# A change to a kernel

A Trainium2 kernel in raw Bass. Each change is traced through the code before it is run; then its result is given, and at the end why.

## The inputs

From the reference program:

~~~python
kernel_name = 'mk_vit_tower_d2_tok_img1024_r4_2260fc'
~~~

The reference program's inputs, by name, type and shape:

~~~text
x: float32 [64, 3, 96, 96]
L0_tok_ln1_w: float32 [768]
L0_tok_W: float32 [256, 768]
L0_tok_ln2_w: float32 [256]
L0_attn_w_qkv: float32 [256, 3072]
L0_attn_reattn_w: float32 [16, 16]
L0_attn_ln_gamma: float32 [16]
L0_attn_ln_beta: float32 [16]
L0_attn_w_out: float32 [1024, 256]
L0_attn_b_out: float32 [256]
L0_ffn_W_in: float32 [2040, 256]
L0_ffn_b_in: float32 [2040]
L0_ffn_W_out: float32 [256, 2040]
L1_attn_w_in: float32 [768, 256]
L1_attn_b_in: float32 [768]
L1_attn_w_out: float32 [256, 256]
L1_attn_b_out: float32 [256]
L1_ffn_gate_w: float32 [256, 16]
L1_ffn_gate_b: float32 [16]
L1_ffn_w1: float32 [16, 256, 352]
L1_ffn_b1: float32 [16, 352]
L1_ffn_w3: float32 [16, 256, 352]
L1_ffn_b3: float32 [16, 352]
L1_ffn_w2: float32 [16, 352, 256]
L1_ffn_b2: float32 [16, 256]
L1_ffn_sw1: float32 [256, 704]
L1_ffn_sb1: float32 [704]
L1_ffn_sw3: float32 [256, 704]
L1_ffn_sb3: float32 [704]
L1_ffn_sw2: float32 [704, 256]
L1_ffn_sb2: float32 [256]
~~~

## The kernel

This version passes the check below. Parts that the changes do not touch are left out, as marked.

~~~python
from contextlib import ExitStack
import numpy as np
import concourse.bass as bass
from concourse import mybir
F32 = mybir.dt.float32
BF16 = mybir.dt.bfloat16
I32 = mybir.dt.int32
U32 = mybir.dt.uint32
ALU = mybir.AluOpType
ACT = mybir.ActivationFunctionType
X = mybir.AxisListType.X
B, L, D = 64, 36, 256
T = B * L
PD = 768
KP = PD // 128
IB = 8
NB = B // IB
TB = IB * L
TT = 96
NT = TB // TT
PAIRS = IB // 2
PT = 2 * L
SLOT = 64
SP2 = SLOT + L
DC = D // 128
H = 16
# ... lines 27 to 30 left out
NG = (L + IG - 1) // IG
LAST = L - (NG - 1) * IG
TREES, NODES = 8, 256
FC = TREES * 2
E_, INTER = 16, 352
SH = 704
SC = (SH + 127) // 128
IC = (INTER + 127) // 128
SLOTS = T * 2
# ... lines 40 to 45 stand in the diff
        out[name] = (at, width)
        at += width
    return out, at
COLS, CW = layout([("ident", 128), ("ones", 128), ("pair", PT), ("own", 2), ("query", IG),
# ... lines 50 to 54 left out
        at, w = COLS[name]
# ... lines 56 to 68 left out
    put("iota", np.tile(np.arange(E_), (128, 1)))
# ... lines 70 to 88 left out
def program(nc, dram, out_dram):
    ctx = ExitStack()
    with ctx:
        def sb(name, shape, dt=F32):
            return ctx.enter_context(nc.sbuf_tensor(name, shape, dt))
        def semaphore(name):
# ... lines 95 to 97 left out
        slot_x = nc.dram_tensor("slot_x", [TILES * 128, D], F32, kind="Internal").ap()
# ... lines 99 to 105 stand in the diff
        def C(name, parts=128):
            at, w = COLS[name]
            return const[0:parts, at:at + w]
        phase1(nc, dram, bank, oh, gate, rank, load, const, C, spill_h, spill_x, slot_x, semaphore)
        phase2(nc, dram, out_dram, bank, oh, gate, rank, load, const, C, spill_h, spill_x, slot_x, slot_y, semaphore)
def wait_apart(eng, sem, value, passed):
    eng.wait_ge(sem, value)
    eng.sem_inc(passed, 1)
class Signal:
    def __init__(self, sem, per, start=0):
        self.sem, self.per, self.start = sem, per, start
    def at(self, rnd, k):
        return rnd * self.per + (self.start + k)
def phase1(nc, dram, bank, oh, gate, rank, load, const, C, spill_h, spill_x, slot_x, semaphore):
    ctx = ExitStack()
    with ctx:
        def sb(name, shape, dt=F32):
            return ctx.enter_context(nc.sbuf_tensor(name, shape, dt))
        def sig(name, per=1, start=0):
            return Signal(semaphore(name), per, start)
# ... lines 126 to 135 left out
        w_gate = sb("w_gate", [128, DC, E_])
        b_gate = sb("b_gate", [TT, E_])
# ... lines 138 to 156 left out
        patch = sb("patch", [TT, NT, PD])
# ... lines 158 to 162 left out
        hM = sb("hM", [TT, NT, D])
        xA = sb("xA", [TT, NT, D])
        xTA = sb("xTA", [128, DC, TB])
# ... lines 166 to 178 left out
        stB = sb("stB", [TT, NT, 6])
        stH = sb("stH", [TT, NT, 6])
        mvH = sb("mvH", [TT, NT, 2])
        rsH = sb("rsH", [TT, 2, NT])
        mvB = sb("mvB", [TT, NT, 2])
        rsB = sb("rsB", [TT, 2, NT])
        hB = sb("hB", [TT, NT, D])
        xB = sb("xB", [TT, NT, D])
        xTB = sb("xTB", [128, DC, TB])
# ... lines 188 to 199 left out
        e1 = soft[0:SP2, :].rearrange("q (h l) -> q h l", h=H)
# ... lines 201 to 213 stand in the diff
        dve_passed = semaphore("dve_passed")
# ... lines 215 to 220 left out
        patch_turned = sig("patch_turned", KP)
# ... lines 222 to 231 left out
        xH_ready = sig("xH_ready", NT)
# ... lines 233 to 235 left out
        qk_ready = sig("qk_ready", 2 * QC)
# ... lines 237 to 243 stand in the diff
        sc_turned = sig("sc_turned", PAIRS)
        sm_steps = sig("sm_steps", 5 * PAIRS)
        exp_done = sig("exp_done", PAIRS)
# ... lines 247 to 250 left out
        att_ready = sig("att_ready", 2 * PAIRS)
        av_done = sig("av_done", 2 * PAIRS)
        av_ready = sig("av_ready", 2 * PAIRS)
        out0_done = sig("out0_done", 2)
        out0_T = sig("out0_T", 2)
        out0_turned = sig("out0_turned", 1)
        hM_ready = sig("hM_ready", NT)
        statsH = sig("statsH", 2 * NT)
        rstdH = sig("rstdH", 2)
        hB_ready = sig("hB_ready", 3 * NT)
        statsB = sig("statsB", 2 * 2 * NT)
        rstdB = sig("rstdB", 2 * 2)
        xB_ready = sig("xB_ready", 2 * NT)
        xB_turned = sig("xB_turned", 3)
        xTB_ready = sig("xTB_ready", 2 * 3)
# ... lines 266 to 283 left out
        o1_ready = sig("o1_ready", PAIRS)
        sh_done = sig("sh_done", 2 * SC)
        sh_tanh = sig("sh_tanh", SC)
# ... lines 287 to 300 stand in the diff
            (w_in1[:, :, :], dram["w_in1"]), (w_out1[:, :, :], dram["w_out1"]), (w_sh1[:, :, :], dram["w_sh1"]),
            (w_sh3[:, :, :], dram["w_sh3"]), (w_sh2[:, :, :], dram["w_sh2"]), (w_gate[:, :, :], dram["w_gate"]),
            (b_gate[:, :], dram["b_gate"].partition_broadcast(TT)), (g_ln1[:, :], dram["g_ln1"]),
# ... lines 304 to 308 left out
            (wx[:, :], dram["wx"]),
# ... lines 310 to 332 stand in the diff
        @block.sync
        def _(sp):
            sp.sem_inc(spilled_h.sem, 16)
            sp.sem_inc(spilled_x.sem, 16)
            for dst, src in loads:
                sp.dma_start(dst, src).then_inc(weights_in, 16)
            sp.wait_ge(made, 1)
            for t in range(TILES):
# ... lines 341 to 347 stand in the diff
                    sp.dma_start(spill_x[bass.ds(r * TB, TB), :].rearrange("(j p) d -> p j d", p=TT),
                                 xB[:, :, :]).then_inc(spilled_x.sem, 16)
                if s == "shN":
                    sp.wait_ge(hB_ready.sem, hB_ready.at(r, 3 * NT))
                    sp.dma_start(spill_h[bass.ds(r * TB, TB), :].rearrange("(j p) d -> p j d", p=TT),
                                 hout).then_inc(spilled_h.sem, 16)
# ... lines 354 to 358 left out
        def _(pool):
# ... lines 360 to 366 left out
            def steps(s, r):
                if s == "patch":
                    wait_apart(pool, patch_stats.sem, patch_stats.at(r, 3 * NT), pool_passed)
                    inverse_root(rsA[:, 1, :], rsA[:, 0, :], mvA[:, :, 1], patch_rstd, r, 0, 1e-5)
# ... lines 371 to 377 stand in the diff
                    p = int(s[1:])
                    wait_apart(pool, mixvar.sem, mixvar.at(r, p + 1), pool_passed)
                    nc.gpsimd.tensor_scalar(var[:, 1, :], var[:, 0, :], 1.0 / H, 1e-3,
                                            ALU.mult, ALU.add).then_inc(mix_rstd.sem, 1)
                    pool.wait_ge(mix_rstd.sem, mix_rstd.at(r, 3 * p + 1))
                    nc.gpsimd.tensor_tensor(var[:, 2, :], var[:, 1, :], minus[0:PT, 0:L], ALU.pow).then_inc(mix_rstd.sem, 1)
                    pool.wait_ge(mix_rstd.sem, mix_rstd.at(r, 3 * p + 2))
                    nc.gpsimd.tensor_tensor(own[:, :, :], var[:, 2, :].unsqueeze(1).to_broadcast([PT, 2, L]),
                                            C("own", PT).unsqueeze(2).to_broadcast([PT, 2, L]),
                                            ALU.mult).then_inc(mix_rstd.sem, 1)
                for g, name in enumerate(["outN", "leafN", "o1N"]):
                    if s == name:
                        st, rs, mv, done, k = (statsH, rsH, mvH, rstdH, 0) if g == 0 else (statsB, rsB, mvB, rstdB, g - 1)
                        wait_apart(pool, st.sem, st.at(r, 2 * NT * (k + 1)), pool_passed)
                        inverse_root(rs[:, 1, :], rs[:, 0, :], mv[:, :, 1], done, r, 2 * k, 1e-5)
            rounds(pool, steps)
        @block.scalar
        def _(act):
            def copy(dst, src, sem, **kw):
                nc.scalar.activation(dst, src, ACT.Identity, **kw).then_inc(sem.sem, 1)
            act.wait_ge(weights_in, WEIGHTS)
            act.wait_ge(made, SETUP)
            def turn_in(xT, turned, ready, r, k):
                act.wait_ge(turned.sem, turned.at(r, k + 1))
                for m in range(DC):
                    copy(xT[:, m, :], bank[(0 if xT is xTA else 5) + m][:, 0:TB], ready)
            def glueB(r, g, bias):
                for m in range(DC):
                    act.wait_ge(projB.sem, projB.at(r, 2 * g + m + 1))
                    if bias is None:
                        copy(yTB[:, m, :], bank[5 + m][:, 0:TB], projB_T)
                    else:
                        copy(yTB[:, m, :], bank[5 + m][:, 0:TB], projB_T, bias=bias[:, m:m + 1])
            def steps(s, r):
# ... lines 412 to 447 left out
                if s[0] == "z" and s != f"z{FC}":
# ... lines 449 to 452 left out
                    copy(zb[:, c % 2, :], bank[5 + c % 2][:, 0:TB], z_half, scale=0.5, bias=b_tree2[:, c:c + 1])
                    act.wait_ge(z_half.sem, z_half.at(r, c + 1))
                    nc.scalar.activation(th[:, c % 2, :], zb[:, c % 2, :], ACT.Tanh).then_inc(z_tanh.sem, 1)
                if s == "leafP1":
                    glueB(r, 0, None)
                if s == "leafX":
                    turn_in(xTB, xB_turned, xTB_ready, r, 1)
                if s == "q1a":
                    for c in (0, 1):
                        act.wait_ge(qkv1_done.sem, qkv1_done.at(r, c + 1))
                        copy(q1[:, c, :], bank[5 + c % 2][:, 0:TB], q1_ready, scale=0.25, bias=b_q1[:, c:c + 1])
                if s == "q1b":
# ... lines 465 to 473 left out
                if s[:2] == "s1":
                    p = int(s[3:])
                    act.wait_ge(sm1_steps.sem, sm1_steps.at(r, 8 * p + 4))
                    nc.scalar.activation(e1, e1, ACT.Exp).then_inc(exp1_done.sem, 1)
                if s == "o1P":
                    glueB(r, 1, b_out1)
                if s == "o1X":
                    turn_in(xTB, xB_turned, xTB_ready, r, 2)
                if s[:2] == "sh" and s[2:].isdigit():
                    c = int(s[2:])
                    n = min(128, SH - 128 * c)
                    act.wait_ge(sh_done.sem, sh_done.at(r, 2 * c + 1))
                    if c >= 2:
                        act.wait_ge(sh_up.sem, sh_up.at(r, c - 1))
                    else:
                        act.wait_ge(leaf_ready.sem, leaf_ready.at(r, FC))
# ... lines 490 to 499 stand in the diff
        @block.tensor
        def _(pe):
            def project(dst, weight, x, cols, chunks, sig_, rows=None):
                for k in range(chunks):
                    n = 128 if rows is None else min(128, rows - 128 * k)
                    last = nc.tensor.matmul(dst, weight[0:n, k, cols], x[0:n, k, :], start=k == 0, stop=k == chunks - 1)
# ... lines 506 to 512 left out
            def turn_back(x, b0, turned):
                for j in range(NT):
                    for m in range(DC):
                        last = nc.tensor.transpose(bank[b0 + m][:, j * TT:(j + 1) * TT],
                                                   x[:, j, m * 128:(m + 1) * 128], ident[0:TT, 0:TT])
                last.then_inc(turned.sem, 1)
# ... lines 519 to 526 left out
            def path(r, c):
# ... lines 528 to 530 left out
                nc.tensor.matmul(bank[7][:, 0:TB], toward[:, (c % 2) * 128:(c % 2 + 1) * 128], dec[:, :],
                                 start=True, stop=True).then_inc(path_done.sem, 1)
            def steps(s, r):
                if s == "turnp":
                    for j in range(NT):
                        pe.wait_ge(patch_norm.sem, patch_norm.at(r, j + 1))
                    for k in range(KP):
                        if k >= 2:
                            pe.wait_ge(patch_T.sem, patch_T.at(r, k - 1))
                        for j in range(NT):
                            last = nc.tensor.transpose(bank[k % 2][:, j * TT:(j + 1) * TT],
# ... lines 542 to 560 left out
                if s == "vsum":
                    pe.wait_ge(xsum_ready.sem, xsum_ready.at(r, 1))
                    for c in range(QC):
                        for k in range(DC):
                            last = nc.tensor.matmul(bank[2][:, c * IB:(c + 1) * IB],
# ... lines 566 to 584 stand in the diff
                    for h in range(H):
                        row = slice(64 * (h % 2), 64 * (h % 2) + 64)
                        for m in range(2):
                            t = slice(p * PT + m * L, p * PT + (m + 1) * L)
                            last = nc.tensor.matmul(bank[h % 2][SLOT * m:SLOT * m + L, (h // 2) * L:(h // 2 + 1) * L],
                                                    qk[row, QC + h // 2, t], qk[row, h // 2, t], start=True, stop=True)
                    last.then_inc(sc_done.sem, 1)
                if s[0] == "T":
                    pe.wait_ge(sc_ready.sem, sc_ready.at(r, 2 * p + 2))
                    for c in range(NG):
                        w = IG if c < NG - 1 else LAST
                        last = nc.tensor.transpose(bank[2][0:H * w, c * SP2:(c + 1) * SP2],
                                                   sc[:, c * IG:c * IG + w, :].rearrange("q i h -> q (i h)"),
# ... lines 598 to 604 stand in the diff
                        dst = bank[3][0:PT, c * 128:(c + 1) * 128] if c < NG - 1 else bank[4][0:PT, 0:H * w]
                        mat = mix8[0:H * w, 0:w, :].rearrange("p i g -> p (i g)")
                        last = nc.tensor.matmul(dst, prob[0:H * w, c, :], mat, start=True, stop=True)
# ... lines 608 to 617 stand in the diff
                if s == "outP":
                    pe.wait_ge(av_ready.sem, av_ready.at(r, 2 * PAIRS))
                    for m in range(DC):
                        project(bank[m][:, 0:TB], w_out0, wide, slice(m * 128, (m + 1) * 128), QC, out0_done)
                if s == "outT":
                    pe.wait_ge(out0_T.sem, out0_T.at(r, 2))
                    turn_out(yTA, 0, out0_turned)
                if s == "outX":
                    if not isinstance(r, int):
                        pe.wait_ge(hB_ready.sem, hB_ready.at(r - 1, 3 * NT))
                    pe.wait_ge(xH_ready.sem, xH_ready.at(r, NT))
                    turn_back(xA, 5, xB_turned)
                if s[0] == "z" and s != f"z{FC}":
                    c = int(s[1:])
                    if c == 0:
                        pe.wait_ge(xTB_ready.sem, xTB_ready.at(r, 2))
                    if c >= 2:
                        pe.wait_ge(z_half.sem, z_half.at(r, c - 1))
                    project(bank[5 + c % 2][:, 0:TB], w_tree, xTB, slice(c * 128, (c + 1) * 128), DC, z_done)
                    if c:
                        path(r, c - 1)
                if s == f"z{FC}":
# ... lines 640 to 690 left out
                if s[:2] == "sh" and s[2:].isdigit():
# ... lines 692 to 695 left out
                    else:
                        pe.wait_ge(xTB_ready.sem, xTB_ready.at(r, 6))
                    project(bank[5][0:n, 0:TB], w_sh1, xTB, slice(c * 128, c * 128 + n), DC, sh_done)
# ... lines 699 to 716 stand in the diff
                        project(bank[5 + m][:, 0:TB], w_sh2, up, slice(m * 128, (m + 1) * 128), SC, projB, rows=SH)
                if s == "shT":
# ... lines 719 to 721 left out
        def _(dve):
# ... lines 723 to 748 left out
            def stats(src, st, mv, j, sig_, r, k):
                v.bn_stats(st, src).then_inc(sig_.sem, 1)
                wait_apart(dve, sig_.sem, sig_.at(r, k + 1), dve_passed)
                v.bn_aggr(mv[:, j, :], st).then_inc(sig_.sem, 1)
            def norm(dst, src, mv, rs, j, sig_):
                v.tensor_scalar(dst, src, mv[:, j, 0:1], rs[:, 1, j:j + 1], ALU.subtract, ALU.mult).then_inc(sig_.sem, 1)
            def add(r, dst, old, base, turned, tk, sem):
                dve.wait_ge(turned.sem, turned.at(r, tk))
# ... lines 757 to 766 stand in the diff
                    norm(x[:, j, :], src[:, j, :], mv, rs, j, x_ready)
            def steps(s, r):
                if s == "patch":
# ... lines 770 to 779 left out
                if s == "ln2":
                    dve.wait_ge(emb_turned.sem, emb_turned.at(r, 1))
                    dve.wait_ge(patch_norm.sem, patch_norm.at(r, NT))
# ... lines 783 to 788 stand in the diff
                    for j in range(NT):
                        norm(hA[:, j, :], bank[j // 2][0:TT, (j % 2) * D:(j % 2 + 1) * D], mvA, rsA, j, emb_steps)
                    for j in range(NT):
                        dve.wait_ge(emb_steps.sem, emb_steps.at(r, j + 1))
                        v.tensor_tensor(hA[:, j, :], hA[:, j, :], g_ln2[:, :], ALU.mult).then_inc(emb_steps.sem, 1)
                    for j in range(NT):
                        dve.wait_ge(emb_steps.sem, emb_steps.at(r, NT + j + 1))
                        v.tensor_tensor(hA[:, j, :], hA[:, j, :], pos[:, j, :], ALU.add).then_inc(emb_steps.sem, 1)
# ... lines 797 to 802 stand in the diff
                        norm(xA[:, j, :], hA[:, j, :], mvA, rsA, j, xA_ready)
                if s == "qk0":
                    dve.wait_ge(xTA_ready.sem, xTA_ready.at(r, 2))
                    v.tensor_reduce(xsum[:, :, :], xTA[:, :, :].rearrange("p c (m l) -> p c m l", m=IB), X,
                                    ALU.add).then_inc(xsum_ready.sem, 1)
                if s == "vsum":
# ... lines 809 to 820 stand in the diff
# ... lines 821 to 832 left out
                    v.reciprocal(pmax[:, 2], pmax[:, 1]).then_inc(sm_steps.sem, 1)
                    dve.wait_ge(sm_steps.sem, sm_steps.at(r, k + 4))
                    v.tensor_tensor(pv, pv, pmax[:, 2].unsqueeze(3).to_broadcast([128, NG, 2, L]),
                                    ALU.mult).then_inc(sm_steps.sem, 1)
# ... lines 837 to 842 stand in the diff
                        src = bank[3 + part][0:PT, 0:n * H].rearrange("q (i g) -> q g i", g=H)
                        v.tensor_tensor(att[:, :, :, i0:i1], src.unsqueeze(2).to_broadcast([PT, H, 2, n]),
                                        own[:, :, i0:i1].unsqueeze(1).to_broadcast([PT, H, 2, n]),
                                        ALU.mult).then_inc(att_ready.sem, 1)
                if s[0] == "W":
                    for half in range(2):
# ... lines 849 to 859 stand in the diff
# ... lines 860 to 870 left out
                    if c < FC:
# ... lines 872 to 875 left out
                        v.scalar_tensor_tensor(zb[:, c % 2, :], th[:, c % 2, :], 1.0, zb[:, c % 2, :],
# ... lines 877 to 884 stand in the diff
                    for b in range(2):
                        src = bank[5 + b][0:SP2, 0:8 * L].rearrange("q (h l) -> q h l", l=L)
                        v.tensor_reduce(m1[:, 0, 8 * b:8 * b + 8], src, X, ALU.max).then_inc(sm1_steps.sem, 1)
                    dve.wait_ge(sm1_steps.sem, sm1_steps.at(r, 8 * p + 2))
                    for b in range(2):
                        src = bank[5 + b][0:SP2, 0:8 * L].rearrange("q (h l) -> q h l", l=L)
# ... lines 891 to 893 left out
                if s[:2] == "r1":
# ... lines 895 to 900 left out
                    for b in range(2):
                        bb = slice(8 * b, 8 * b + 8)
                        dst = r1[:, :, :].rearrange("q (c b a) d -> q b c a d", c=2, b=2)[:, b]
                        v.tensor_tensor(dst, m1[:, 1, bb].rearrange("q (c a) -> q c a", c=2).unsqueeze(3).to_broadcast([SP2, 2, 4, 16]),
                                        m1[:, 2, bb].rearrange("q (c a) -> q c a", c=2).unsqueeze(3).to_broadcast([SP2, 2, 4, 16]),
                                        ALU.mult).then_inc(sm1_steps.sem, 1)
                    dve.wait_ge(r1_turned.sem, r1_turned.at(r, p + 1))
                    dve.wait_ge(v1_ready.sem, v1_ready.at(r, 2))
                    tok = slice(p * PT, (p + 1) * PT)
                    v.tensor_tensor(o1[:, :, tok], v1[:, :, tok], bank[7][:, 0:2 * PT].rearrange("q (c t) -> q c t", c=DC),
# ... lines 911 to 917 stand in the diff
                    dve.wait_ge(sh_half.sem, sh_half.at(r, c + 1))
                    dve.wait_ge(sh_tanh.sem, sh_tanh.at(r, c + 1))
                    v.scalar_tensor_tensor(zb[0:nn, c % 2, :], th[0:nn, c % 2, :], 1.0, zb[0:nn, c % 2, :],
                                           ALU.add, ALU.mult).then_inc(sh_silu.sem, 1)
                    dve.wait_ge(sh_silu.sem, sh_silu.at(r, c + 1))
                    dve.wait_ge(sh_done.sem, sh_done.at(r, 2 * c + 2))
                    if c == SC - 1:
# ... lines 925 to 980 stand in the diff
    with ctx:
        def sb(name, shape, dt=F32):
            return ctx.enter_context(nc.sbuf_tensor(name, shape, dt))
# ... lines 984 to 987 left out
        back = sb("back", [TT, 2 * GT, D])
# ... lines 989 to 1047 left out
        turned = bank[0][:, 0:D]
# ... lines 1049 to 1093 left out
            nc.tensor.matmul(bank[0][0:E_, 0:128], load[:, :], C("ones", TT), start=True, stop=True).then_inc(counted, 1)
# ... lines 1095 to 1153 left out
        def _(dve):
# ... lines 1155 to 1204 left out
            for g in range(GT):
                if g % 4 == 0:
                    dve.wait_ge(gathered[g // 4], 16 * 8)
# ... lines 1208 to 1214 stand in the diff
    from concourse.bass_utils import run_bass_kernel_spmd
# ... lines 1216 to 1232 left out
    sh2 = np.zeros((SC * 128, D), f)
# ... lines 1234 to 1266 left out
~~~

## The check

Each version is built for the chip and then run in the instruction-level simulator with its race detector on. The run must end, and the outputs must be finite and agree with the reference within bounds. A version can fail by a data race, a semaphore race, a deadlock, NaN or inf, wrong values, a read of memory that it has not written, or a refusal by the build. The simulator fills memory that was never written with NaN and refuses most reads of bytes that still belong to an earlier tile.

## Change 1, to the kernel above

~~~diff
--- before.py
+++ after.py
@@ -40,6 +40,8 @@
 TILES = (SLOTS + E_ * 127) // 128
 GT = T // TT
 SETUP = 27
+LOOKED_UP = 2 * NT + 7
+RT_STEPS = LOOKED_UP + 7
 def layout(parts):
     at, out = 0, {}
     for name, width in parts:
@@ -99,7 +101,7 @@
         slot_y = nc.dram_tensor("slot_y", [TILES * 128, D], F32, kind="Internal").ap()
         bank = [ctx.enter_context(nc.psum_tensor(f"bank{i}", [128, 512], F32)) for i in range(8)]
         oh = sb("oh", [TT, 2, GT, E_])
-        gate = sb("gate", [TT, GT, 2])
+        gate = sb("gate", [TT, 2, GT])
         rank = sb("rank", [TT, 2, GT])
         load = sb("load", [TT, E_])
         const = sb("const", [128, CW])
@@ -201,13 +203,14 @@
         yTB = soft[:, :].rearrange("p (c t) -> p c t", c=DC)
         m1 = sb("m1", [SP2, 3, H])
         r1 = sb("r1", [SP2, H, 16])
-        lg = sb("lg", [TT, 2, E_])
-        top = sb("top", [TT, 8])
-        topi = sb("topi", [TT, 8], U32)
-        topf = sb("topf", [TT, 2])
-        gsum = sb("gsum", [TT, 4])
-        both = sb("both", [TT, E_])
-        rk = sb("rk", [TT, 2, E_])
+        lg = sb("lg", [TT, NT, E_])
+        ex = sb("ex", [TT, NT, E_])
+        top = sb("top", [TT, NT, 8])
+        topi = sb("topi", [TT, NT, 8], U32)
+        topf = sb("topf", [TT, NT, 2])
+        gsum = sb("gsum", [TT, 4, NT])
+        both = sb("both", [TT, NT, E_])
+        pick = r1[0:TT, :, :].rearrange("q h d -> q (h d)")[:, 0:2 * NT * E_].rearrange("q (b j e) -> q b j e", b=2, j=NT)
         zero = up[:, SC - 1, 0:D]
         weights_in = semaphore("weights_in")
         pe_passed = semaphore("pe_passed")
@@ -237,7 +240,7 @@
         xsum_ready = sig("xsum_ready", 1)
         vsum_done = sig("vsum_done", 1)
         vbias_ready = sig("vbias_ready", 1)
-        v_done = sig("v_done", PAIRS)
+        v_done = sig("v_done", 2 * PAIRS)
         v_ready = sig("v_ready", 2 * PAIRS)
         sc_done = sig("sc_done", PAIRS)
         sc_ready = sig("sc_ready", 2 * PAIRS)
@@ -287,14 +290,14 @@
         sh_half = sig("sh_half", SC)
         sh_silu = sig("sh_silu", SC)
         sh_up = sig("sh_up", SC)
-        lg_done = sig("lg_done", NT)
-        rt_steps = sig("rt_steps", 14 * NT)
-        rt_exp = sig("rt_exp", NT)
-        rank_done = sig("rank_done", NT)
+        lg_done = sig("lg_done", 1)
+        rt_steps = sig("rt_steps", RT_STEPS)
+        rt_exp = sig("rt_exp", 1)
+        rank_done = sig("rank_done", 1)
         spilled_h = sig("spilled_h", 16, 16)
         spilled_x = sig("spilled_x", 16, 16)
         zeroed = semaphore("zeroed")
-        ranked = sig("ranked", 2 * NT)
+        ranked = sig("ranked", 4 + NT)
         loads = [
             (const[:, :], dram["const"]), (w_tok[:, :, :], dram["w_tok"]), (w_qkv[:, :, :], dram["w_qkv"]),
             (w_out0[:, :, :], dram["w_out0"]), (w_tree[:, :, :], dram["w_tree"]), (w_leaf[:, :, :], dram["w_leaf"]),
@@ -310,23 +313,29 @@
         ]
         WEIGHTS = 16 * len(loads)
         ident = C("ident")
-        A_STEPS = (["patch", "turnp", "embed", "turne", "ln2", "xA", "qk0", "qk1", "qk2", "qk3", "vsum", "S0", "V0", "T0"]
-                   + ["M0", "S1", "W0", "V1", "T1", "M1", "S2", "W1", "V2", "T2", "M2", "S3", "W2", "V3", "T3", "M3", "W3"]
-                   + ["outP", "outT", "outN", "outX"])
-        B_STEPS = ([f"z{c}" for c in range(FC + 1)] + ["leafP0", "leafP1", "leafT", "leafN", "leafX", "q1a", "q1b", "q1c"]
-                   + ["s1_0", "r1_0", "s1_1", "r1_1", "s1_2", "r1_2", "s1_3", "r1_3", "o1P", "o1T", "o1N", "o1X"]
-                   + [f"sh{c}" for c in range(SC)] + ["rt0", "rt1", "rt2", "shP", "shT", "shN"])
-        MIXED = """patch turnp embed z0 z1 turne z2 z3 z4 ln2 z5 z6 z7 z8 xA z9 z10 qk0 z11 qk1 z12 qk2 z13 z14 qk3 z15 vsum
-            z16 S0 V0 T0 leafP0 M0 S1 leafP1 leafT W0 V1 T1 leafN M1 S2 leafX q1a q1b q1c W1 V2 T2 s1_0 M2 S3 r1_0 s1_1
-            W2 V3 T3 r1_1 s1_2 M3 r1_2 s1_3 W3 r1_3 outP o1P o1T outT o1N outN o1X sh0 sh1 sh2 sh3 sh4 sh5 rt0 rt1 rt2
-            shP shT shN outX""".split()
+        A_STEPS = """turnp embed turne ln2 ln3 ln4 xA qk0 qk1 qk2 qk3 vsum S0 T0 V0 M0 S1 T1 N0 W0 M1 V1 S2 T2 N1 W1 M2
+            V2 S3 T3 N2 W2 M3 V3 N3 W3 outP outT outN outM outX""".split()
+        B_STEPS = ([f"z{c}" for c in range(FC + 1)] + """leafP0 leafP1 leafT leafN leafM leafX q1a q1b q1c s1_0 r1_0 s1_1
+            r1_1 s1_2 r1_2 s1_3 r1_3 o1P o1T o1N o1M o1X sh0 lg sh1 sh2 sh3 rk sh4 sh5 shP shT shN""".split())
+        MIXED = """turnp embed z0 z1 turne ln2 z2 z3 z4 ln3 z5 z6 ln4 z7 z8 xA z9 z10 qk0 z11 qk1 z12 qk2 z13 z14 qk3 z15 vsum
+            z16 S0 leafP0 T0 V0 leafP1 M0 leafT S1 leafN T1 N0 leafM leafX W0 M1 V1 q1a q1b q1c S2 T2 s1_0 N1 W1 M2 V2
+            r1_0 s1_1 S3 T3 r1_1 s1_2 N2 W2 M3 V3 r1_2 s1_3 r1_3 o1P o1T o1N N3 o1M W3 o1X outP sh0 outT lg outN sh1 sh2
+            outM sh3 rk patch sh4 sh5 outX shP shT shN""".split()
         assert [s for s in MIXED if s in A_STEPS] == A_STEPS and [s for s in MIXED if s in B_STEPS] == B_STEPS
         def rounds(eng, steps):
+            def both_threads(r, last):
+                for s in MIXED:
+                    if s != "patch":
+                        steps(s, r if s in A_STEPS else r - 1)
+                    elif not last:
+                        steps(s, r + 1)
+            steps("patch", 0)
             for s in A_STEPS:
                 steps(s, 0)
-            with eng.Fori(1, NB) as i:
-                for s in MIXED:
-                    steps(s, i if s in A_STEPS else i - 1)
+            steps("patch", 1)
+            with eng.Fori(1, NB - 1) as i:
+                both_threads(i, False)
+            both_threads(NB - 1, True)
             for s in B_STEPS:
                 steps(s, NB - 1)
         block = ctx.enter_context(nc.Block())
@@ -341,7 +350,8 @@
                 sp.dma_start(slot_x[t * 128:(t + 1) * 128, :], zero).then_inc(zeroed, 16)
             def steps(s, r):
                 if s == "patch":
-                    sp.wait_ge(patch_turned.sem, patch_turned.at(r, 0))
+                    if not isinstance(r, int) or r:
+                        sp.wait_ge(patch_turned.sem, patch_turned.at(r - 1, KP))
                     sp.dma_start(patch[:, :, :], dram["patches"][bass.ds(r * TT, TT), :, :]).then_inc(patch_in.sem, 16)
                 if s == "o1X":
                     sp.wait_ge(xB_ready.sem, xB_ready.at(r, 2 * NT))
@@ -371,7 +381,7 @@
                 if s == "ln2":
                     wait_apart(pool, emb_stats.sem, emb_stats.at(r, 2 * NT), pool_passed)
                     inverse_root(rsA[:, 1, :], rsA[:, 0, :], mvA[:, :, 1], emb_rstd, r, 0, 1e-5)
-                if s == "ln2":
+                if s == "ln3":
                     wait_apart(pool, statsA.sem, statsA.at(r, 2 * NT), pool_passed)
                     inverse_root(rsA[:, 1, :], rsA[:, 0, :], mvA[:, :, 1], rstdA, r, 0, 1e-5)
                 if s[0] == "M":
@@ -490,10 +500,9 @@
                     copy(zb[0:n, c % 2, :], bank[5][0:n, 0:TB], sh_half, scale=0.5, bias=b_sh12[0:n, c:c + 1])
                     act.wait_ge(sh_half.sem, sh_half.at(r, c + 1))
                     nc.scalar.activation(th[0:n, c % 2, :], zb[0:n, c % 2, :], ACT.Tanh).then_inc(sh_tanh.sem, 1)
-                if s[:2] == "rt":
-                    j = int(s[2:])
-                    act.wait_ge(rt_steps.sem, rt_steps.at(r, 14 * j + 3))
-                    nc.scalar.activation(lg[:, 1, :], lg[:, 1, :], ACT.Exp).then_inc(rt_exp.sem, 1)
+                if s == "lg":
+                    act.wait_ge(rt_steps.sem, rt_steps.at(r, NT + 2))
+                    nc.scalar.activation(ex[:, :, :], ex[:, :, :], ACT.Exp).then_inc(rt_exp.sem, 1)
                 if s == "shP":
                     glueB(r, 2, b_sh2)
             rounds(act, steps)
@@ -566,19 +575,21 @@
                                                     w_qkv[:, k, 2 * INNER + c * 128:2 * INNER + (c + 1) * 128],
                                                     xsum[:, k, :], start=k == 0, stop=k == DC - 1)
                     last.then_inc(vsum_done.sem, 1)
-                p = int(s[1:]) if s[0] in "SVTMW" else 0
+                p = int(s[1:]) if s[0] in "SVTMNW" else 0
                 if s[0] == "V":
-                    if p:
-                        pe.wait_ge(av_ready.sem, av_ready.at(r, 2 * p))
                     for n in range(2):
+                        if p:
+                            pe.wait_ge(av_ready.sem, av_ready.at(r, 2 * (p - 1) + n + 1))
+                        else:
+                            pe.wait_ge(sc_ready.sem, sc_ready.at(r, n + 1))
                         for k in range(DC):
-                            last = nc.tensor.matmul(bank[3 + n][0:PT, :], xTA[:, k, p * PT:(p + 1) * PT],
+                            last = nc.tensor.matmul(bank[n][0:PT, :], xTA[:, k, p * PT:(p + 1) * PT],
                                                     w_qkv[:, k, 2 * INNER + 512 * n:2 * INNER + 512 * (n + 1)],
                                                     start=k == 0, stop=k == DC - 1)
-                    last.then_inc(v_done.sem, 1)
+                        last.then_inc(v_done.sem, 1)
                 if s[0] == "S":
                     if p:
-                        wait_apart(pe, sc_ready.sem, sc_ready.at(r, 2 * p), pe_passed)
+                        wait_apart(pe, v_ready.sem, v_ready.at(r, 2 * p), pe_passed)
                     else:
                         pe.wait_ge(vbias_ready.sem, vbias_ready.at(r, 1))
                         wait_apart(pe, qk_ready.sem, qk_ready.at(r, 2 * QC), pe_passed)
@@ -598,7 +609,8 @@
                                                    ident[0:SP2, 0:SP2])
                     last.then_inc(sc_turned.sem, 1)
                 if s[0] == "M":
-                    pe.wait_ge(v_ready.sem, v_ready.at(r, 2 * p + 2))
+                    if p:
+                        pe.wait_ge(att_ready.sem, att_ready.at(r, 2 * p))
                     pe.wait_ge(sm_steps.sem, sm_steps.at(r, 5 * p + 5))
                     for c in range(NG):
                         w = IG if c < NG - 1 else LAST
@@ -608,10 +620,12 @@
                     last.then_inc(mixed.sem, 1)
                 if s[0] == "W":
                     pe.wait_ge(att_ready.sem, att_ready.at(r, 2 * p + 2))
+                    pe.wait_ge(v_ready.sem, v_ready.at(r, 2 * p + 2))
+                    pe.wait_ge(sc_ready.sem, sc_ready.at(r, min(2 * p + 4, 2 * PAIRS)))
                     for half in range(2):
                         for g in range(8 * half, 8 * half + 8):
                             at = (g // 2 - 4 * half) * PT
-                            last = nc.tensor.matmul(bank[3 + half][64 * (g % 2):64 * (g % 2) + 64, at:at + PT],
+                            last = nc.tensor.matmul(bank[half][64 * (g % 2):64 * (g % 2) + 64, at:at + PT],
                                                     val[:, g * DH:(g + 1) * DH],
                                                     att[:, g, :, :].rearrange("q m i -> q (m i)"), start=True, stop=True)
                         last.then_inc(av_done.sem, 1)
@@ -699,18 +713,21 @@
                     if c:
                         pe.wait_ge(sh_up.sem, sh_up.at(r, c))
                     project(bank[6][0:n, 0:TB], w_sh3, xTB, slice(c * 128, c * 128 + n), DC, sh_done)
-                if s[:2] == "rt":
-                    j = int(s[2:])
-                    if j:
-                        pe.wait_ge(rt_steps.sem, rt_steps.at(r, 14 * j))
-                    for k in range(DC):
-                        last = nc.tensor.matmul(bank[7][0:TT, 0:E_], xTB[:, k, j * TT:(j + 1) * TT], w_gate[:, k, :],
-                                                start=k == 0, stop=k == DC - 1)
+                if s == "lg":
+                    for j in range(NT):
+                        for k in range(DC):
+                            last = nc.tensor.matmul(bank[7][0:TT, j * E_:(j + 1) * E_], xTB[:, k, j * TT:(j + 1) * TT],
+                                                    w_gate[:, k, :], start=k == 0, stop=k == DC - 1)
                     last.then_inc(lg_done.sem, 1)
-                    pe.wait_ge(rt_steps.sem, rt_steps.at(r, 14 * j + 9))
-                    nc.tensor.matmul(bank[7][0:TT, 64:64 + E_], C("below", TT), both[:, :], start=True, stop=False)
-                    nc.tensor.matmul(bank[7][0:TT, 64:64 + E_], C("ones", TT)[:, 0:TT], load[:, :],
-                                     start=False, stop=True).then_inc(rank_done.sem, 1)
+                if s == "rk":
+                    pe.wait_ge(rt_steps.sem, rt_steps.at(r, LOOKED_UP))
+                    for j in range(NT):
+                        dst = bank[7][0:TT, 64 + j * E_:64 + (j + 1) * E_]
+                        nc.tensor.matmul(dst, C("below", TT), both[:, j, :], start=True, stop=False)
+                        for e in range(j):
+                            nc.tensor.matmul(dst, C("ones", TT)[:, 0:TT], both[:, e, :], start=False, stop=False)
+                        last = nc.tensor.matmul(dst, C("ones", TT)[:, 0:TT], load[:, :], start=False, stop=True)
+                    last.then_inc(rank_done.sem, 1)
                 if s == "shP":
                     pe.wait_ge(sh_up.sem, sh_up.at(r, SC))
                     for m in range(DC):
@@ -757,10 +774,11 @@
                 for j in range(NT):
                     v.tensor_tensor(dst[:, j, :], bank[base + j // 2][0:TT, (j % 2) * D:(j % 2 + 1) * D],
                                     old[:, j, :], ALU.add).then_inc(sem.sem, 1)
-            def normed(r, k, x, x_ready, src, ready, st, mv, rs, stats_, rstd):
+            def measured(r, k, src, ready, st, mv, stats_):
                 for j in range(NT):
                     dve.wait_ge(ready.sem, ready.at(r, NT * k + j + 1))
                     stats(src[:, j, :], st[:, j, :], mv, j, stats_, r, 2 * (NT * k + j))
+            def normed(r, k, x, x_ready, src, mv, rs, stats_, rstd):
                 dve.wait_ge(stats_.sem, stats_.at(r, 2 * NT * (k + 1)))
                 dve.wait_ge(rstd.sem, rstd.at(r, 2 * (k + 1)))
                 for j in range(NT):
@@ -783,6 +801,7 @@
                     for j in range(NT):
                         src = bank[j // 2][0:TT, (j % 2) * D:(j % 2 + 1) * D]
                         stats(src, stA[:, j, 0:6], mvA, j, emb_stats, r, 2 * j)
+                if s == "ln3":
                     dve.wait_ge(emb_stats.sem, emb_stats.at(r, 2 * NT))
                     dve.wait_ge(emb_rstd.sem, emb_rstd.at(r, 2))
                     pos = C("pos", TT).rearrange("p (j d) -> p j d", j=NT)
@@ -797,6 +816,7 @@
                     for j in range(NT):
                         dve.wait_ge(emb_steps.sem, emb_steps.at(r, 2 * NT + j + 1))
                         stats(hA[:, j, :], stA[:, j, 0:6], mvA, j, statsA, r, 2 * j)
+                if s == "ln4":
                     dve.wait_ge(statsA.sem, statsA.at(r, 2 * NT))
                     dve.wait_ge(rstdA.sem, rstdA.at(r, 2))
                     for j in range(NT):
@@ -809,12 +829,12 @@
                     dve.wait_ge(vsum_done.sem, vsum_done.at(r, 1))
                     v.tensor_tensor(vbias[:, :, :], bank[2][:, 0:QC * IB].rearrange("p (c m) -> p c m", c=QC),
                                     b_head[:, :].unsqueeze(2).to_broadcast([128, QC, IB]), ALU.mult).then_inc(vbias_ready.sem, 1)
-                p = int(s[1:]) if s[0] in "SVTMW" else 0
+                p = int(s[1:]) if s[0] in "SVTMNW" else 0
                 if s[0] == "V":
-                    dve.wait_ge(v_done.sem, v_done.at(r, p + 1))
                     for e in range(2):
+                        dve.wait_ge(v_done.sem, v_done.at(r, 2 * p + e + 1))
                         v.tensor_tensor(val[:, 512 * e:512 * (e + 1)].rearrange("q (h d) -> q h d", h=8),
-                                        bank[3 + e][0:PT, :].rearrange("q (h d) -> q h d", h=8),
+                                        bank[e][0:PT, :].rearrange("q (h d) -> q h d", h=8),
                                         g_head[:, 8 * e:8 * e + 8].unsqueeze(2).to_broadcast([PT, 8, DH]),
                                         ALU.mult).then_inc(v_ready.sem, 1)
                 if s[0] == "T":
@@ -837,6 +857,7 @@
                 if s[0] == "M":
                     dve.wait_ge(squared.sem, squared.at(r, 2 * p + 2))
                     v.tensor_reduce(var[:, 0, :], sq[:, :, :], X, ALU.add).then_inc(mixvar.sem, 1)
+                if s[0] == "N":
                     dve.wait_ge(mix_rstd.sem, mix_rstd.at(r, 3 * p + 3))
                     for part, (i0, i1) in enumerate(((0, 32), (32, L))):
                         n = i1 - i0
@@ -849,11 +870,13 @@
                         dve.wait_ge(av_done.sem, av_done.at(r, 2 * p + half + 1))
                         bias = vbias[:, 4 * half:4 * half + 4, 2 * p:2 * p + 2].unsqueeze(3).to_broadcast([128, 4, 2, L])
                         v.tensor_tensor(wide[:, 4 * half:4 * half + 4, p * PT:(p + 1) * PT].rearrange("q c (m l) -> q c m l", m=2),
-                                        bank[3 + half][:, 0:4 * PT].rearrange("q (c m l) -> q c m l", c=4, m=2),
+                                        bank[half][:, 0:4 * PT].rearrange("q (c m l) -> q c m l", c=4, m=2),
                                         bias, ALU.add).then_inc(av_ready.sem, 1)
                 if s == "outN":
                     add(r, hM, hA, 0, out0_turned, 1, hM_ready)
-                    normed(r, 0, xA, xH_ready, hM, hM_ready, stH, mvH, rsH, statsH, rstdH)
+                    measured(r, 0, hM, hM_ready, stH, mvH, statsH)
+                if s == "outM":
+                    normed(r, 0, xA, xH_ready, hM, mvH, rsH, statsH, rstdH)
                 if s[0] == "z":
                     c = int(s[1:])
                     if c:
@@ -877,8 +900,10 @@
                                                ALU.add, ALU.mult).then_inc(z_silu.sem, 1)
                 if s == "leafN":
                     add(r, hB, hM, 5, projB_turned, 1, hB_ready)
+                    measured(r, 0, hB, hB_ready, stB, mvB, statsB)
+                if s == "leafM":
                     dve.wait_ge(spilled_x.sem, spilled_x.at(r, 0))
-                    normed(r, 0, xB, xB_ready, hB, hB_ready, stB, mvB, rsB, statsB, rstdB)
+                    normed(r, 0, xB, xB_ready, hB, mvB, rsB, statsB, rstdB)
                 if s[:2] == "s1":
                     p = int(s[3:])
                     dve.wait_ge(sc1_done.sem, sc1_done.at(r, p + 1))
@@ -911,7 +936,9 @@
                                     ALU.mult).then_inc(o1_ready.sem, 1)
                 if s == "o1N":
                     add(r, hB, hB, 5, projB_turned, 2, hB_ready)
-                    normed(r, 1, xB, xB_ready, hB, hB_ready, stB, mvB, rsB, statsB, rstdB)
+                    measured(r, 1, hB, hB_ready, stB, mvB, statsB)
+                if s == "o1M":
+                    normed(r, 1, xB, xB_ready, hB, mvB, rsB, statsB, rstdB)
                 if s[:2] == "sh" and s[2:].isdigit():
                     c = int(s[2:])
                     nn = min(128, SH - 128 * c)
@@ -925,56 +952,70 @@
                         dve.wait_ge(zeroed, 16 * TILES)
                     v.scalar_tensor_tensor(up[0:nn, c, :], bank[6][0:nn, 0:TB], b_sh3[0:nn, c:c + 1], zb[0:nn, c % 2, :],
                                            ALU.add, ALU.mult).then_inc(sh_up.sem, 1)
-                if s[:2] == "rt":
-                    route(r, int(s[2:]))
+                if s == "lg":
+                    gates(r)
+                if s == "rk":
+                    ranks(r)
                 if s == "shN":
                     add(r, hout, hB, 5, projB_turned, 3, hB_ready)
             def two_images(full):
                 return bass.AP(full.tensor, full.offset, [list(full.ap[0]), list(full.ap[1]), [SLOT, 2], [1, L]])
-            def route(r, j):
-                k = 14 * j
+            def gates(r):
                 at = [0]
                 def do(ins):
                     at[0] += 1
                     ins.then_inc(rt_steps.sem, 1)
                 def own_wait():
-                    dve.wait_ge(rt_steps.sem, rt_steps.at(r, k + at[0]))
-                g = r * NT + j
-                dve.wait_ge(lg_done.sem, lg_done.at(r, j + 1))
-                do(v.tensor_tensor(lg[:, 0, :], bank[7][0:TT, 0:E_], b_gate[:, :], ALU.add))
-                wait_apart(dve, rt_steps.sem, rt_steps.at(r, k + at[0]), dve_passed)
-                do(v.max(top[:, :], lg[:, 0, :]))
+                    dve.wait_ge(rt_steps.sem, rt_steps.at(r, at[0]))
+                g = bass.ds(r * NT, NT)
+                tile_by_expert = [TT, NT, E_]
+                dve.wait_ge(lg_done.sem, lg_done.at(r, 1))
+                do(v.tensor_tensor(lg[:, :, :], bank[7][0:TT, 0:NT * E_].rearrange("q (j e) -> q j e", j=NT),
+                                   b_gate[:, :].unsqueeze(1).to_broadcast(tile_by_expert), ALU.add))
+                wait_apart(dve, rt_steps.sem, rt_steps.at(r, at[0]), dve_passed)
+                for j in range(NT):
+                    do(v.max(top[:, j, :], lg[:, j, :]))
                 own_wait()
-                do(v.tensor_scalar(lg[:, 1, :], lg[:, 0, :], top[:, 0:1], None, ALU.subtract))
-                do(v.max_index(topi[:, :], top[:, :], lg[:, 0, :]))
+                do(v.tensor_tensor(ex[:, :, :], lg[:, :, :], top[:, :, 0:1].to_broadcast(tile_by_expert), ALU.subtract))
+                assert at[0] == NT + 2
+                for j in range(NT):
+                    do(v.max_index(topi[:, j, :], top[:, j, :], lg[:, j, :]))
                 own_wait()
-                do(v.tensor_copy(topf[:, :], topi[:, 0:2]))
+                do(v.tensor_copy(topf[:, :, :], topi[:, :, 0:2]))
                 own_wait()
                 for e in range(2):
-                    do(v.tensor_scalar(oh[:, e, bass.ds(g, 1), :].rearrange("q a e -> q (a e)"), C("iota", TT), topf[:, e:e + 1], None, ALU.is_equal))
-                dve.wait_ge(rt_exp.sem, rt_exp.at(r, j + 1))
-                do(v.tensor_reduce(gsum[:, 0:1], lg[:, 1, :], X, ALU.add))
+                    do(v.tensor_tensor(oh[:, e, g, :], C("iota", TT).unsqueeze(1).to_broadcast(tile_by_expert),
+                                       topf[:, :, e:e + 1].to_broadcast(tile_by_expert), ALU.is_equal))
                 own_wait()
-                do(v.tensor_tensor(both[:, :], oh[:, 0, bass.ds(g, 1), :].rearrange("q a e -> q (a e)"),
-                                   oh[:, 1, bass.ds(g, 1), :].rearrange("q a e -> q (a e)"), ALU.add))
-                assert at[0] == 9
-                do(v.reciprocal(gsum[:, 1:2], gsum[:, 0:1]))
+                do(v.tensor_tensor(both[:, :, :], oh[:, 0, g, :], oh[:, 1, g, :], ALU.add))
+                dve.wait_ge(rt_exp.sem, rt_exp.at(r, 1))
+                do(v.tensor_reduce(gsum[:, 0, :], ex[:, :, :], X, ALU.add))
                 own_wait()
-                do(v.tensor_tensor(rk[:, :, :], oh[:, :, bass.ds(g, 1), :].rearrange("q b a e -> q b (a e)"),
-                                   lg[:, 1, :].unsqueeze(1).to_broadcast([TT, 2, E_]), ALU.mult))
+                assert at[0] == LOOKED_UP
+                do(v.reciprocal(gsum[:, 1, :], gsum[:, 0, :]))
+                for e in range(2):
+                    do(v.tensor_tensor(pick[:, e, :, :], oh[:, e, g, :], ex[:, :, :], ALU.mult))
                 own_wait()
-                do(v.tensor_reduce(gsum[:, 2:4], rk[:, :, :], X, ALU.add))
+                for e in range(2):
+                    do(v.tensor_reduce(gsum[:, 2 + e, :], pick[:, e, :, :], X, ALU.add))
                 own_wait()
-                do(v.tensor_scalar(gate[:, bass.ds(g, 1), :].rearrange("q a b -> q (a b)"), gsum[:, 2:4], gsum[:, 1:2], None, ALU.mult))
-                dve.wait_ge(rank_done.sem, rank_done.at(r, j + 1))
-                do(v.tensor_tensor(rk[:, :, :], oh[:, :, bass.ds(g, 1), :].rearrange("q b a e -> q b (a e)"),
-                                   bank[7][0:TT, 64:64 + E_].unsqueeze(1).to_broadcast([TT, 2, E_]), ALU.mult))
-                own_wait()
-                assert at[0] == 14
-                v.tensor_reduce(rank[:, :, bass.ds(g, 1)].rearrange("q b a -> q (b a)"), rk[:, :, :], X,
-                                ALU.add).then_inc(ranked.sem, 1)
-                v.tensor_tensor(load[:, :], load[:, :], both[:, :], ALU.add).then_inc(ranked.sem, 1)
-                dve.wait_ge(ranked.sem, ranked.at(r, 2 * j + 2))
+                for e in range(2):
+                    do(v.tensor_tensor(gate[:, e, g], gsum[:, 2 + e, :], gsum[:, 1, :], ALU.mult))
+                assert at[0] == RT_STEPS
+            def ranks(r):
+                g = bass.ds(r * NT, NT)
+                dve.wait_ge(rank_done.sem, rank_done.at(r, 1))
+                dve.wait_ge(rt_steps.sem, rt_steps.at(r, RT_STEPS))
+                for e in range(2):
+                    v.tensor_tensor(pick[:, e, :, :], oh[:, e, g, :],
+                                    bank[7][0:TT, 64:64 + NT * E_].rearrange("q (j e) -> q j e", j=NT),
+                                    ALU.mult).then_inc(ranked.sem, 1)
+                for j in range(NT):
+                    dve.wait_ge(ranked.sem, ranked.at(r, 2 + j))
+                    v.tensor_tensor(load[:, :], load[:, :], both[:, j, :], ALU.add).then_inc(ranked.sem, 1)
+                dve.wait_ge(ranked.sem, ranked.at(r, 2 + NT))
+                for e in range(2):
+                    v.tensor_reduce(rank[:, e, g], pick[:, e, :, :], X, ALU.add).then_inc(ranked.sem, 1)
             rounds(dve, steps)
 def phase2(nc, dram, out_dram, bank, oh, gate, rank, load, const, C, spill_h, spill_x, slot_x, slot_y, semaphore):
     ctx = ExitStack()
@@ -1208,7 +1249,7 @@
                 for e in range(2):
                     if e:
                         dve.wait_ge(added, 2 * g + 1)
-                    v.scalar_tensor_tensor(h[:, g, :], back[:, e * GT + g, :], gate[:, g, e:e + 1], h[:, g, :],
+                    v.scalar_tensor_tensor(h[:, g, :], back[:, e * GT + g, :], gate[:, e, g:g + 1], h[:, g, :],
                                            ALU.mult, ALU.add).then_inc(added, 1)
 def kernel(**inputs):
     import concourse.bacc as bacc
~~~

### Trace

1. Diff in order.
 - Constants: `LOOKED_UP = 2*NT+7`, `RT_STEPS = LOOKED_UP+7`.
 - `gate` becomes [TT, 2, GT]. `lg`, `top`, `topi`, `topf`, `gsum` and `both` gain an NT axis, and `ex` is new, with one. `pick` is a view of `r1`.
 - Signals: `v_done` 2*PAIRS; `lg_done`, `rt_exp` and `rank_done` 1 per round; `rt_steps` RT_STEPS; `ranked` 4+NT.
 - A_STEPS, B_STEPS and MIXED are reordered. `patch` leaves the lists and runs one round ahead, the loop is `Fori(1, NB-1)`, and the last mixed round is unrolled with an int.
 - SP: `patch` waits for `patch_turned.at(r-1, KP)`.
 - Pool: the second root moves to `ln3`. ACT: one Exp in `lg`.
 - PE: V and W move from banks 3,4 to banks 0,1 with new waits. M waits for `att_ready`. `lg` and `rk` replace `rt*` in bank 7.
 - DVE: `measured`/`normed` split, `ln2/ln3/ln4` split, V and W read banks 0,1, N is split from M, and `gates` and `ranks` are new. Phase 2 reads `gate[:, e, g:g+1]`.

2. Sizes. TB = 8*36 = 288, NT = 3, NB = 8, PAIRS = 4. `pick` takes 2*3*16 = 96 of 256 columns of `r1`, and TT = 96 rows fit SP2 = 100. The router tiles grow by a few hundred bytes per partition; the total cannot be formed from the printed lines.

3. Router counts in `gates`: 1 add, 3 max (4), 1 subtract (5 = NT+2, the value ACT awaits), 3 max_index (8), 1 copy (9), 2 is_equal (11), both (12), reduce (13 = LOOKED_UP). Then reciprocal 14, picks 16, reduces 18, gates 20 = RT_STEPS. The asserts hold. `ranked`: 2 + 3 + 2 = 7 = 4+NT, and the load chain waits at 2, 3, 4, then 5 before the reductions. The counts agree.

4. Is bank 7 safe between `lg` and `rk`? PE waits for `rt_steps` 13 before writing columns 64 to 111, which is past the add that reads the logits. The `rk` groups run one after another, each beginning with `start=True`, so a cleared written-bit never hits an open group. The Trainium skill's PSUM page says such a clear touches bits, not data. Closed by `pe.wait_ge(rt_steps.sem, rt_steps.at(r, LOOKED_UP))`.

5. Banks 0,1 in attention: S0 T0 V0 M0 S1 T1 N0 W0 M1 V1 S2.
 - V0 half n waits `sc_ready` n+1. Which half reads which bank is in a line left out.
 - S1 waits `v_ready` 2, so both V0 banks are read.
 - W0 waits `sc_ready` min(4, 8) = 4, so S1's scores are read.
 - V1 waits `av_ready` 1 and 2, then S2 waits `v_ready` 4.
 - W2 waits 8 with S3 already issued; W3 waits min(10, 8) = 8.
 No cycle and no overlap appears here.

6. `val`, `att` and `own`. V1's DVE write of `val` follows `v_done`, whose matmuls come after W0 on PE; matmuls complete in program order by the TensorE page. N1 writes `att` after `mix_rstd`, which hangs on `mixed` of M1, also after W0. M1 overwrites banks 3,4 after `att_ready` 2, so N0 has read them. Nothing open.

7. Patch ahead by one. SP waits `patch_turned.at(r-1, KP)`: for r = 1 that is 6, reached by turnp of round 0. Loop trips i = 1..6 load patches 2..7, and round 7 loads none. turnp of the next round writes banks 0,1; its `patch_norm` wait follows outN's adds on the DVE queue. The counts work.

8. Tail of MIXED. Previously it ended `shP shT shN outX`. Now it ends `sh3 rk patch sh4 sh5 outX shP shT shN`. Does outX's wait still fit this place? The PE block for outX is unchanged:
 `if not isinstance(r, int): pe.wait_ge(hB_ready.sem, hB_ready.at(r - 1, 3 * NT))`.
 In `both_threads`, outX is an A step with r = i, and inside the `Fori` i is not a Python int, so the wait is emitted.

9. Value at i = 1. `hB_ready = sig("hB_ready", 3 * NT)` has per 9 and start 0, so `at(0, 9)` = 9. DVE increments of `hB_ready` for round 0: leafN's `add` gives 3, o1N's gives 6, and shN's `add(r, hout, hB, 5, projB_turned, 3, hB_ready)` gives 9. Only shN brings the count from 6 to 9.

10. Can shN run before outX on PE? Its `add` begins `dve.wait_ge(turned.sem, turned.at(r, tk))` with `projB_turned` and 3. The third turn is the shT step; its body is left out, but the data shN reads in banks 5,6 are the result of w_sh2, produced by shP's `project(bank[5 + m]..., w_sh2, ..., projB)` and turned for token rows. shP is on the PE queue after outX in the new MIXED, and so is shT. PE would have to pass outX's wait to reach either.

11. Could another increment fill the gap? Round 1's leafN is in the next trip, behind the stalled PE. DVE itself continues through outM, rk, patch(2), sh4 and sh5, then stops at shN. ACT's outX waits for `xB_turned`, and its shP would wait for `projB`. SP waits for `hB_ready` 9 in shN. Every stream depends on PE, which holds at 6 of 9.

12. Does the Python-int case avoid it? Round 0 in the prologue skips the wait correctly, and the unrolled round 7 would skip it too. Neither helps trip i = 1, which comes before round 7. (Without the wait, sh5's last reads of banks 5 and 6 would need another ordering line before the transposes; this is never reached.)

13. Anything earlier? The prologue order of A is consistent on PE, DVE and Pool: N_p sits after M_p and before M_{p+1}; ln3 on DVE waits `emb_rstd`, made by Pool in ln2, and ln4 waits `rstdA`, made in ln3. The new DVE operands are ordinary SBUF or single-PSUM inputs. Phase 2's `gate[:, e, g:g+1]` matches the written layout. The printed lines show no fault before trip 1's tail.

14. Weighing. The stall at outX in the first loop trip is certain on every schedule: PE awaits the third set of `hB_ready` increments, which need shP and shT queued behind that wait on the same engine. The forecast is a deadlock, with an unseen build refusal or race in left-out lines as the small remainder.

Verdict before the run: it deadlocks (chance of passing: 3 in 100).

### Result

The version deadlocked.

~~~text
DeadlockException: Deadlock detected!
simulate(): machine quiescent with 12 timeline(s) still parked — deadlock:
  Core 0: DVE waits for PE, PE waits for DVE.
  The program has branches, so an instruction said to be still to come may never run.
  Core 0: DVE is stuck at I-5165 (TensorTensor, kernel.py:775): projB_turned (Sem156) is 2 and must be >= 3. PE I-2210 (Matmult, kernel.py:519) adds 1 on each pass of its loop, and PE is stuck in that loop at I-2782; 8 more instructions would add to it.
  Core 0: PE is stuck at I-2782 (EventSemaphore, just before kernel.py:525): hB_ready (Sem148) is 6 and must be >= 9. DVE I-4628 (TensorTensor, kernel.py:775) adds 1 on each pass of its loop, and DVE is stuck in that loop at I-5165; 26 more instructions would add to it.
  Core 0: SP is stuck at I-173 (DMA
~~~

## Trying a fix

Steps 8 to 11 found it: PE at `outX` sees `hB_ready` 6, needs 9; DVE in `shN` sees `projB_turned` 2, needs 3. Moving `outX` behind `shN` restores bank order. Unrolled round 7 skips that wait (step 12), so nonzero integers need it. The SP line is cut.

~~~diff
--- before.py
+++ after.py
@@ -321,5 +321,5 @@
             z16 S0 leafP0 T0 V0 leafP1 M0 leafT S1 leafN T1 N0 leafM leafX W0 M1 V1 q1a q1b q1c S2 T2 s1_0 N1 W1 M2 V2
             r1_0 s1_1 S3 T3 r1_1 s1_2 N2 W2 M3 V3 r1_2 s1_3 r1_3 o1P o1T o1N N3 o1M W3 o1X outP sh0 outT lg outN sh1 sh2
-            outM sh3 rk patch sh4 sh5 outX shP shT shN""".split()
+            outM sh3 rk patch sh4 sh5 shP shT shN outX""".split()
         assert [s for s in MIXED if s in A_STEPS] == A_STEPS and [s for s in MIXED if s in B_STEPS] == B_STEPS
         def rounds(eng, steps):
@@ -638,5 +638,5 @@
                     turn_out(yTA, 0, out0_turned)
                 if s == "outX":
-                    if not isinstance(r, int):
+                    if not isinstance(r, int) or r:
                         pe.wait_ge(hB_ready.sem, hB_ready.at(r - 1, 3 * NT))
                     pe.wait_ge(xH_ready.sem, xH_ready.at(r, NT))
~~~

`shP`, `shT` and `shN` now precede `outX`, so `hB_ready` reaches 9 per round before its transposes touch banks 5 and 6. Round 7 waits for 63, which `shN` of round 6 supplies. No count or space changes, and both order asserts still hold. The remaining risk is a second fault hidden by the early stall, such as another round-0 exemption in a line left out or a wrong half order at `V0`. Chance of passing: 77 in 100.

The patched version passed the check.

The run bears out the moved `outX`: the deadlock is gone and no second fault shows (the patched version was not run on a chip). It cures the fault and gives up one part of the change, the place of `outX` ahead of `shP`, so those transposes no longer come before the shared layer's last projection. The `or r` hunk was not tested alone; the printed lines call for it, as `xH_ready` comes from `outM`, before `shN`.

## Why change 1 failed

An engine works through its own queue in order and cannot pass an unmet wait, so a wait whose last increment depends on later work of the same queue never ends. The rule comes from the code and the message. Before the change, MIXED ended `shP shT shN outX`, which kept the needed work ahead of the wait, and the last mixed round was a loop trip, where the wait was emitted. The same semaphore program would hang a chip (not run); the Trainium skill's page on debugging hangs lists unsatisfiable waits among the usual causes.

The trace in hindsight. The forecast was right, by the right cause. Steps 8 to 11 decided it, and the message and the run of the patched version agree with them. Step 1 says that `patch` leaves the lists; it leaves A_STEPS alone, and MIXED still names it, as step 8 quotes, which changes nothing in the forecast. Step 5 left open which half reads which bank, and step 10 did not see the body of shT; the message confirms that the third increment of `projB_turned` was missing.

Step 12 also named a second hazard: in the unrolled round 7 the wait is skipped. It was never reached in the failing version. With `outX` back behind `shN`, what is left unordered without the wait is the DVE's reads of banks 5 and 6 in `shN` against the transposes. The patched version emits the wait there, but no run tried it without.

To carry over. When steps are reordered in an interleaved schedule, recheck each cross-round wait that a moved step carries: the instructions that lead to its last increment must not now stand behind it on the same engine's queue. Also look at the waits that an `isinstance(r, int)` test drops when a trip is unrolled.
